# A change to a kernel

A Trainium2 kernel in raw Bass. Each change is traced through the code before it is run; then its result is given, and at the end why.

## The inputs

From the reference program:

~~~python
kernel_name = 'mk_gnn_ffn_d2_gnn_r8_8d4dd6'
~~~

The reference program's inputs, by name, type and shape:

~~~text
x: float32 [6250, 256]
src: int32 [206250]
dst: int32 [206250]
edge_attr_3: float32 [206250, 3]
L0_gnn_W: float32 [256, 256]
L0_gnn_a_src: float32 [8, 32]
L0_gnn_a_dst: float32 [8, 32]
L0_gnn_edge_W: float32 [256, 3]
L0_gnn_edge_b: float32 [256]
L0_gnn_bias: float32 [256]
L0_ffn_Wr: float32 [256, 8]
L0_ffn_br: float32 [8]
L0_ffn_ln_g: float32 [8, 256]
L0_ffn_ln_b: float32 [8, 256]
L0_ffn_W1: float32 [8, 256, 1024]
L0_ffn_b1: float32 [8, 1024]
L0_ffn_W2: float32 [8, 1024, 256]
L0_ffn_b2: float32 [8, 256]
L1_gnn_W: float32 [256, 256]
L1_gnn_attn_l: float32 [1, 8, 32]
L1_gnn_attn_r: float32 [1, 8, 32]
L1_gnn_bias: float32 [256]
L1_ffn_gate_w: float32 [256, 8]
L1_ffn_gate_b: float32 [8]
L1_ffn_w1: float32 [8, 256, 1024]
L1_ffn_b1: float32 [8, 1024]
L1_ffn_w2: float32 [8, 1024, 256]
L1_ffn_b2: float32 [8, 256]
~~~

## The kernel

This version passes the check below. Parts that the changes do not touch are left out, as marked.

~~~python
from contextlib import ExitStack
import numpy as np
import concourse.bass as bass
from concourse import mybir
F32 = mybir.dt.float32
BF16 = mybir.dt.bfloat16
I32 = mybir.dt.int32
ALU = mybir.AluOpType
ACT = mybir.ActivationFunctionType
AX_X = mybir.AxisListType.X
P = 128
N, D, E = 6250, 256, 206250
HEADS, DH = 8, 32
NT = -(-N // P)
NP = NT * P
EC = -(-E // P)
E_LAST = E - (P - 1) * EC
WIN = P // HEADS
STEP = 484
NI = -(-E // STEP)
IT = -(-NI // P)
MAXW = NI + -(-N // WIN)
WT = -(-(MAXW + 1) // P)
RB = 256
NR = P * EC // RB
CH = 4
CK = P
BE = CH * CK
# ... lines 29 to 38 stand in the diff
FLOOR = -1.0e20
EPS = 1e-5
ROW = D + HEADS
PAIRS = 9
K_ENC = PAIRS * 4
def semaphores(nc, ctx, prefix):
# ... lines 45 to 48 left out
    def sem(name):
        taken.append(nc.alloc_semaphore(prefix + name))
        return taken[-1]
    ctx.callback(retire)
    return sem
def hold(eng, sem, value, passed):
    eng.wait_ge(sem, value)
    eng.sem_inc(passed, 1)
def plan_phase(nc, io, dr):
    with ExitStack() as ctx:
        sb = lambda n, s, d: ctx.enter_context(nc.sbuf_tensor("pl_" + n, s, d))
        ps = lambda n, s: ctx.enter_context(nc.psum_tensor("pl_" + n, s, F32))
        sem = semaphores(nc, ctx, "pl_")
        dst_i = sb("dst_i", [P, EC], I32)
        src_i = sb("src_i", [P, EC], I32)
        dst_f = sb("dst_f", [P, EC], F32)
        pmax = sb("pmax", [P, EC], F32)
        smin = sb("smin", [P, EC], F32)
        attr = sb("attr", [P, EC, 3], F32)
# ... lines 68 to 75 stand in the diff
        allone = sb("allone", [P, P], F32)
        ends = sb("ends", [P, 4], F32)
        erow = sb("erow", [1, 4, P + 1], F32)
# ... lines 79 to 99 left out
        bwi = sb("bwi", [P, 2], I32)
        wi = sb("wi", [P, 1], I32)
        winb = sb("winb", [P, 3], F32)
        nbf = sb("nbf", [1, 4], F32)
        nbi = sb("nbi", [1, 4], I32)
        pt = ps("pt", [P, 512])
        pb = ps("pb", [P, 1024])
        pc = ps("pc", [P, 512])
# ... lines 108 to 114 stand in the diff
        s_wg = [sem(f"wg{k}") for k in range(4)]
        full = NI // P
        block = ctx.enter_context(nc.Block())
        @block.gpsimd
        def _(pool):
            nc.gpsimd.memset(ident[:, :], 0.0).then_inc(s_const, 1)
# ... lines 121 to 151 left out
            with pool.Fori(0, tiles) as u:
                hold(pool, s_bt, u * 2 + 1, s_go)
                pool.indirect_dma_start(winb[:, :], None, dr["win"][:, :],
                                        bass.IndirectOffsetOnAxis(wi[:, 0:1], 0)).then_inc(s_wq, 16)
        @block.sync
        def _(sp):
            sp.wait_ge(s_pad, 1)
            v = io["dst"]
            sp.dma_start(dst_i[0:P - 1, :], v[0:(P - 1) * EC].rearrange("(p e) -> p e", p=P - 1)).then_inc(s_in, 16)
            sp.dma_start(dst_i[P - 1:P, 0:E_LAST], v[(P - 1) * EC:E].rearrange("(p e) -> p e", p=1)).then_inc(s_in, 16)
            sp.wait_ge(s_pad, 3)
            v = io["edge_attr_3"]
            sp.dma_start(attr[0:P - 1, :, :], v[0:(P - 1) * EC, :].rearrange("(p e) c -> p e c", p=P - 1)).then_inc(s_attr, 16)
            sp.dma_start(attr[P - 1:P, 0:E_LAST, :], v[(P - 1) * EC:E, :].rearrange("(p e) c -> p e c", p=1)).then_inc(s_attr, 16)
            v = io["src"]
            sp.dma_start(src_i[0:P - 1, :], v[0:(P - 1) * EC].rearrange("(p e) -> p e", p=P - 1)).then_inc(s_bl, 16)
            sp.dma_start(src_i[P - 1:P, 0:E_LAST], v[(P - 1) * EC:E].rearrange("(p e) -> p e", p=1)).then_inc(s_bl, 16)
            sp.wait_ge(s_final, 1)
# ... lines 170 to 176 stand in the diff
                    left = dr["pmax"][(full * P + s) * STEP:E:STEP]
                    sp.dma_start(vg[0:left.shape[0], s, full:full + 1], left.rearrange("(p e) -> p e", e=1)).then_inc(s_grid, 16)
                for s, name in ((0, "pmax"), (1, "smin")):
# ... lines 180 to 188 stand in the diff
            sp.dma_start(dr["nblk"][:, :], nbi[0:1, :]).then_inc(s_tab, 16)
# ... lines 190 to 202 stand in the diff
                act.wait_ge(s_rest, i)
                nc.scalar.copy(part[:, i, :, :], rest[:, :, :]).then_inc(s_split, 1)
            act.wait_ge(s_pad, 7)
            act.wait_ge(s_split, 3)
            for i in range(3):
                for c in range(3):
                    act.dma_start(dr["attrp"][4 * i + c, 0:P * EC].rearrange("(p e) -> p e", p=P), part[:, i, c, :]).then_inc(s_tab, 16)
                act.dma_start(dr["attrp"][4 * i + 3, 0:P * EC].rearrange("(p e) -> p e", p=P),
                              ones[:, 0 if i == 0 else 1, :]).then_inc(s_tab, 16)
            act.dma_start(dr["attrp"][:, P * EC:EP], tail_b[:, :]).then_inc(s_tab, 16)
        @block.tensor
        def _(pe):
# ... lines 215 to 222 left out
            for s in range(2):
                for c in range(0, NR, 512):
                    mm = nc.tensor.matmul(pn[:, s, c:min(c + 512, NR)], allone[0:1, :], brow[0:1, s, c:min(c + 512, NR)],
# ... lines 226 to 230 left out
            for r in range(2):
                for t in range(IT):
                    mm = nc.tensor.matmul(pb[:, r * 512 + t * P:r * 512 + (t + 1) * P], iv[:, r, t:t + 1].to_broadcast([P, P]), ident[:, :],
# ... lines 234 to 236 left out
            for t in range(IT):
                mm = nc.tensor.matmul(pc[:, t * P:(t + 1) * P], iv[:, 2, t:t + 1].to_broadcast([P, P]), ident[:, :], start=True, stop=True)
# ... lines 239 to 243 left out
            for t in range(WT):
                mm = nc.tensor.matmul(pb[:, t * P:(t + 1) * P], cum[:, t:t + 1].to_broadcast([P, P]), ident[:, :],
# ... lines 246 to 248 left out
        def _(v):
            steps = [0]
# ... lines 251 to 262 left out
            nc.vector.memset(dst_i[:, :], PAD_DST).then_inc(s_pad, 1)
            nc.vector.memset(src_i[:, :], 0).then_inc(s_pad, 1)
            nc.vector.memset(attr[:, :, :], 0.0).then_inc(s_pad, 1)
            nc.vector.memset(tail_i[:, :], 0).then_inc(s_pad, 1)
            nc.vector.memset(tail_b[:, :], 0.0).then_inc(s_pad, 1)
# ... lines 268 to 273 stand in the diff
            done(nc.vector.tensor_tensor_scan(pmax[:, :], dst_f[:, :], dst_f[:, :], -1.0, ALU.max, ALU.max))
            done(nc.vector.tensor_tensor_scan(smin[:, ::-1], dst_f[:, ::-1], dst_f[:, ::-1], float(PAD_DST), ALU.min, ALU.min))
            done(nc.vector.tensor_copy(ends[:, 0:1], pmax[:, EC - 1:EC]))
# ... lines 277 to 378 left out
def node_phase(nc, io, dr, layer):
    first = layer == 0
    with ExitStack() as ctx:
        sb = lambda n, s, d: ctx.enter_context(nc.sbuf_tensor(f"n{layer}_" + n, s, d))
        ps = lambda n, s: ctx.enter_context(nc.psum_tensor(f"n{layer}_" + n, s, F32))
        sem = semaphores(nc, ctx, f"n{layer}_")
        U = 7
# ... lines 386 to 395 left out
        amask = sb("amask", [P, 2, HEADS], F32)
        amat = sb("amat", [P, 2, 2 * HEADS], F32)
        ident = sb("ident", [P, P], F32)
        ncol = sb("ncol", [P, NT], F32)
# ... lines 400 to 406 stand in the diff
        ps_h = ps("ps_h", [P, 2, 512])
        ps_t = ps("ps_t", [P, 2, 512])
        ps_a = ps("ps_a", [P, 2, 512])
        s_x = [sem(f"x{c}") for c in range(U)]
        s_w, s_const, s_zero, s_stat, s_var, s_std, s_xn, s_chain = (sem(n) for n in ("w", "const", "zero", "stat", "var", "std", "xn", "chain"))
        s_wt, s_wts, s_amat, s_xt, s_xts, s_h, s_hts, s_hrow, s_a, s_acp, s_pass, s_passp, s_xg, s_pa = (
            sem(n) for n in ("wt", "wts", "amat", "xt", "xts", "h", "hts", "hrow", "a", "acp", "pass", "passp", "xg", "pa"))
        s_st = [sem(f"st{k}") for k in range(U)]
        a_names = ("L0_gnn_a_src", "L0_gnn_a_dst") if first else ("L1_gnn_attn_l", "L1_gnn_attn_r")
        n_st = 16 * (3 if first else 2)
        slot = lambda k: k % 2
# ... lines 418 to 420 left out
        def _(sp):
# ... lines 422 to 426 left out
            for c in range(U):
                if first and c == U - 1:
# ... lines 429 to 431 left out
                    sp.dma_start(xs[0:N - (NT - 1) * P, NT - 1, :], io["x"][(NT - 1) * P:N, :]).then_inc(s_x[c], 16)
# ... lines 433 to 436 left out
            for k in range(U):
                sp.sem_inc(s_st[k], 16)
            with sp.Fori(0, NT // U) as i:
                for k in range(U):
                    hold(sp, s_hrow, i * U + (k + 3), s_pass)
                    hold(sp, s_acp, i * U + (k + 3), s_pass)
                    n0 = i * (U * P) + k * P
                    sp.dma_start(dr["table"][bass.ds(n0, P), :], row[:, k, :]).then_inc(s_st[k], 16)
# ... lines 445 to 451 stand in the diff
        def _(pool):
            nc.gpsimd.memset(ident[:, :], 0.0).then_inc(s_const, 1)
            nc.gpsimd.memset(amask[:, :, :], 1.0).then_inc(s_const, 1)
            pool.wait_ge(s_const, 2)
            nc.gpsimd.affine_select(out=ident[:, :], in_=ident[:, :], compare_op=ALU.not_equal, fill=1.0, base=0,
                                    pattern=[[-1, P]], channel_multiplier=1).then_inc(s_const, 1)
            nc.gpsimd.affine_select(out=amask[:, :, :], in_=amask[:, :, :], compare_op=ALU.is_ge, fill=0.0, base=0,
                                    pattern=[[P, 2], [-DH, HEADS]], channel_multiplier=1).then_inc(s_const, 1)
            pool.wait_ge(s_const, 4)
            nc.gpsimd.affine_select(out=amask[:, :, :], in_=amask[:, :, :], compare_op=ALU.is_ge, fill=0.0, base=DH - 1,
                                    pattern=[[-P, 2], [DH, HEADS]], channel_multiplier=-1).then_inc(s_const, 1)
# ... lines 463 to 465 left out
        def _(pe):
            pe.wait_ge(s_const, 6)
            pe.wait_ge(s_w, 48)
            if first:
                for o in range(2):
                    for i in range(2):
                        mm = nc.tensor.transpose(ps_x[:, i, o * P:(o + 1) * P], w_in[:, o, i * P:(i + 1) * P], ident[:, :])
# ... lines 473 to 475 left out
            def turn(i, k):
                hold(pe, s_xg, i * U + (k + 1), s_passp)
                hold(pe, s_xts, left(i, k), s_passp)
                for c in range(2):
                    mm = nc.tensor.transpose(ps_x[:, slot(k), c * P:(c + 1) * P], xg[:, k, c * P:(c + 1) * P], ident[:, :])
                mm.then_inc(s_xt, 1)
            def project(i, k):
# ... lines 483 to 485 left out
                for c in range(2):
                    nc.tensor.matmul(ps_h[:, slot(k), 0:D], xt[:, k, c, :], w[:, c, :], start=(c == 0), stop=(c == 1))
                for o in range(2):
                    for c in range(2):
                        mm = nc.tensor.matmul(ps_t[:, slot(k), o * P:(o + 1) * P], w[:, c, o * P:(o + 1) * P], xt[:, k, c, :],
                                              start=(c == 0), stop=(c == 1))
                mm.then_inc(s_h, 1)
            def logits(i, k):
# ... lines 494 to 500 stand in the diff
                turn(i, 1)
                for k in range(U):
# ... lines 503 to 509 left out
        def _(act):
            if first:
                act.wait_ge(s_wt, 1)
                nc.scalar.copy(w[:, :, :], ps_x[:, 0:2, 0:D]).then_inc(s_wts, 1)
# ... lines 514 to 536 left out
        def _(v):
            steps = [0]
# ... lines 539 to 562 left out
            v.sem_inc(s_var, 1)
            v.wait_ge(s_std, 1)
            done(nc.vector.reciprocal(rstd[:, :], std[:, :]))
            v.sem_inc(s_hts, 2)
            v.sem_inc(s_acp, 2)
            def normalise(i, k):
                t = i * U + k
                nc.vector.tensor_scalar(xg[:, k, :], xs[:, bass.ds(t, 1), :], mean[:, bass.ds(t, 1)], rstd[:, bass.ds(t, 1)],
                                        ALU.subtract, ALU.mult).then_inc(s_xg, 1)
# ... lines 572 to 578 stand in the diff
                nc.vector.tensor_copy(wcol[:, k, :, 1], ps_a[:, slot(k), HEADS:2 * HEADS])
                nc.vector.tensor_copy(row[:, k, D:ROW], ps_a[:, slot(k), 0:HEADS]).then_inc(s_acp, 1)
            with v.Fori(0, NT // U) as i:
# ... lines 582 to 588 left out
def edge_phase(nc, io, dr, layer):
    first = layer == 0
    with ExitStack() as ctx:
        sb = lambda n, s, d: ctx.enter_context(nc.sbuf_tensor(f"e{layer}_" + n, s, d))
        ps = lambda n, s: ctx.enter_context(nc.psum_tensor(f"e{layer}_" + n, s, F32))
        sem = semaphores(nc, ctx, f"e{layer}_")
        ident = sb("ident", [P, P], F32)
        hmask = sb("hmask", [P, 2, HEADS], F32)
        own_i = sb("own_i", [P, HEADS], I32)
        prow_i = sb("prow_i", [P, 1], I32)
        own = sb("own", [P, HEADS], F32)
# ... lines 600 to 608 stand in the diff
        encr = sb("encr", [P, 2, 2, BE], F32)
        bd = sb("bd", [P, 2, 2, P], F32)
        mask = sb("mask", [P, 2, BE], F32)
        x = sb("x", [P, BE], F32)
        z = sb("z", [P, BE], F32)
        lk = sb("lk", [P, 2, BE], F32)
        prob = sb("prob", [P, 2, BE], F32)
        pt = sb("pt", [P, 2, CH * P], F32)
        mx = sb("mx", [P, 4], F32)
        nmo = sb("nmo", [P, UN], F32)
        negm = sb("negm", [P, UN], F32)
        corr = sb("corr", [P, UN], F32)
        denb = sb("denb", [P, UN], F32)
        den = sb("den", [P, 3], F32)
        dia = sb("dia", [P, HEADS, DH], F32)
        dg = sb("dg", [P, DH], F32)
# ... lines 625 to 631 stand in the diff
        w_enc = sb("w_enc", [K_ENC, D], BF16)
        ps_e = ps("ps_e", [P, 2, 512])
        ps_s = ps("ps_s", [P, 2, 512])
        ps_t = ps("ps_t", [P, 2, 512])
        ps_o = ps("ps_o", [P, 2, 512])
        s_nb, s_const, s_w, s_wp, s_we, s_init = (sem(n) for n in ("nb", "const", "w", "wp", "we", "init"))
        s_load = [sem(f"load{k}") for k in range(UN)]
# ... lines 639 to 647 stand in the diff
            return eng.value_load(nbi[0:1, 0:1], min_val=1, max_val=MAXS)
        block = ctx.enter_context(nc.Block())
        @block.sync
        def _(sp):
            sp.dma_start(nbi[0:1, :], dr["nblk"][:, :]).then_inc(s_nb, 16)
            if first:
                with nc.allow_non_contiguous_dma(reason="a 256 x 3 matrix transposed, once"):
                    sp.dma_start(w_st[0:3, :], io["L0_gnn_edge_W"].rearrange("o c -> c o")).then_inc(s_w, 16)
                sp.dma_start(w_st[3:4, :], io["L0_gnn_edge_b"].rearrange("(a o) -> a o", a=1)).then_inc(s_w, 16)
                sp.wait_ge(s_wp, 1)
# ... lines 658 to 701 stand in the diff
            nc.gpsimd.memset(ident[:, :], 0.0).then_inc(s_const, 1)
            nc.gpsimd.memset(hmask[:, :, :], 1.0).then_inc(s_const, 1)
            pool.wait_ge(s_const, 2)
            nc.gpsimd.affine_select(out=ident[:, :], in_=ident[:, :], compare_op=ALU.not_equal, fill=1.0, base=0,
                                    pattern=[[-1, P]], channel_multiplier=1).then_inc(s_const, 1)
            nc.gpsimd.affine_select(out=hmask[:, :, :], in_=hmask[:, :, :], compare_op=ALU.is_ge, fill=0.0, base=0,
                                    pattern=[[P, 2], [-DH, HEADS]], channel_multiplier=1).then_inc(s_const, 1)
            pool.wait_ge(s_const, 4)
            nc.gpsimd.affine_select(out=hmask[:, :, :], in_=hmask[:, :, :], compare_op=ALU.is_ge, fill=0.0, base=DH - 1,
                                    pattern=[[-P, 2], [DH, HEADS]], channel_multiplier=-1).then_inc(s_const, 1)
# ... lines 712 to 726 stand in the diff
                    hold(pool, s_o, i * UN + (k + 2), s_pg)
                    gather(k, i + 1)
            for k in range(UN):
                hold(pool, s_rows[k], steps * (16 * CH) + 16 * CH, s_pg)
        @block.tensor
        def _(pe):
# ... lines 733 to 735 left out
            pe.sem_inc(s_o, 1)
# ... lines 737 to 742 left out
            def score(b, p):
# ... lines 744 to 751 left out
                for j in range(CH):
                    mm = nc.tensor.matmul(ps_s[:, p, j * CK:(j + 1) * CK], arep[0:CK, p, j, :, :].rearrange("p t h -> p (t h)"),
                                          ident[0:CK, 0:CK], start=not first, stop=True, skip_group_check=True)
                mm.then_inc(s_s, 1)
            def turn(b, p):
                hold(pe, s_exp, b + 1, s_pp)
                hold(pe, s_pt, b + 1, s_pp)
# ... lines 759 to 767 stand in the diff
                mm.then_inc(s_o, 1)
            def encs(b):
# ... lines 770 to 775 stand in the diff
            score(1, 1)
            encs(2)
            turn(0, 0)
            if not first:
                total(0, 0, 0)
            steps = steps_of(pe)
            with pe.Fori(0, steps) as i:
                for q in range(UN):
                    score(i * UN + (q + 2), q % 2)
                    if first:
# ... lines 786 to 792 stand in the diff
            if first:
                total(steps * UN, 0, 0)
            turn(steps * UN + 1, 1)
            total(steps * UN + 1, 1, 1)
        @block.scalar
        def _(act):
            act.sem_inc(s_relu, 1)
            act.sem_inc(s_pt, 1)
            def relu(b, p, half):
# ... lines 802 to 804 left out
                nc.scalar.activation(encr[:, p, half, :], ps_e[:, half, :], ACT.Relu).then_inc(s_relu, 1)
# ... lines 806 to 834 left out
            steps = steps_of(act)
# ... lines 836 to 846 left out
        def _(v):
# ... lines 848 to 858 left out
            if first:
# ... lines 860 to 862 left out
                nc.vector.tensor_tensor(w_rest[:, :], w_st[:, :], w_part[:, 0, :], ALU.subtract).then_inc(s_init, 1)
                v.wait_ge(s_init, 9)
                nc.vector.tensor_copy(w_part[:, 1, :], w_rest[:, :]).then_inc(s_init, 1)
                v.wait_ge(s_init, 10)
                nc.vector.tensor_tensor(w_rest[:, :], w_rest[:, :], w_part[:, 1, :], ALU.subtract).then_inc(s_init, 1)
                v.wait_ge(s_init, 11)
# ... lines 869 to 879 stand in the diff
            def counted(base):
                n = [0]
                def did(ins):
                    ins.then_inc(s_v, 1)
                    n[0] += 1
                    return base + n[0]
# ... lines 886 to 900 left out
            def sums_c(c_pos, k, did):
                need(c_pos)
                did(nc.vector.reciprocal(den[:, 2:3], den[:, 1:2]))
                return did(nc.vector.scalar_tensor_tensor(acc[:, :], acc[:, :], corr[:, k:k + 1], dg[:, :], ALU.mult, ALU.add))
            def sums_d(b, c_acc, k):
                need(c_acc)
                hold(v, s_out, b * 16 + 16, s_pv)
                nc.vector.tensor_scalar(res[:, k, :], acc[:, :], den[:, 2:3], None, ALU.mult).then_inc(s_fin, 1)
# ... lines 909 to 915 stand in the diff
                if inside:
                    c_den = sums_a(b - 2, p, kf, did)
                did(masks(kn, turns if k + 1 < UN else turns + 1, 1 - p))
                if inside:
                    c_pos = sums_b(c_den, did)
                else:
                    need(base)
                hold(v, s_s, b + 1, s_pv)
                nc.vector.tensor_tensor_reduce(
                    out=x[:, :], in0=ps_s[:, p, :], in1=mask[:, p, :], scale=1.0, scalar=3.0 * MASKED,
                    op0=ALU.add, op1=ALU.max, accum_out=mx[:, 0:1]).then_inc(s_a, 1)
                if inside:
                    c_acc = sums_c(c_pos, kf, did)
                if behind:
                    diagonal(kn, turns if k + 1 < UN else turns + 1, 1 - p)
                hold(v, s_a, b + 2, s_pv)
# ... lines 932 to 938 stand in the diff
                need(c_z)
                did(nc.vector.scalar_tensor_tensor(lk[:, p, :], x[:, :], wc[:, k, 1:2], z[:, :], ALU.add, ALU.max))
                need(c_lm)
# ... lines 942 to 951 stand in the diff
                diagonal(2, 0, 0)
            step(1, 1, 0, 1, 1 + SCO, False)
            steps = steps_of(v)
            before = 1 + 2 * SCO
# ... lines 956 to 962 stand in the diff
SUB = TB // P
EXP, FF = 8, 1024
FC = FF // P
DC = D // P
CAP = -(-(5 * N) // (4 * EXP))
# ... lines 968 to 971 left out
def ffn_phases(nc, io, dr, layer, src, out):
    first = layer == 0
# ... lines 974 to 981 left out
    with ExitStack() as outer:
# ... lines 983 to 988 left out
        with ExitStack() as ctx:
            sb = lambda n, s, d: ctx.enter_context(nc.sbuf_tensor(f"r{layer}_" + n, s, d))
            ps = lambda n, s: ctx.enter_context(nc.psum_tensor(f"r{layer}_" + n, s, F32))
            sem = semaphores(nc, ctx, f"r{layer}_")
# ... lines 993 to 998 left out
            ident = sb("ident", [P, P], F32)
# ... lines 1000 to 1026 left out
            s_w, s_const, s_zero, s_fill, s_sum, s_chain, s_stat, s_var, s_std, s_agu, s_xtn = (
                sem(n) for n in ("w", "const", "zero", "fill", "sum", "chain", "stat", "var", "std", "agu", "xtn"))
            s_xg, s_t, s_xT, s_l, s_lg, s_pick, s_cnt, s_slot, s_sc, s_pp, s_pa, s_pv, s_soft, s_exp, s_in = (
# ... lines 1030 to 1033 left out
            def _(sp):
                sp.wait_ge(s_zero, 2)
                for c in range(R):
                    rest = N - (NT - 1) * P
# ... lines 1038 to 1083 left out
            def _(pe):
                pe.wait_ge(s_const, 8)
                pe.wait_ge(s_w, 48)
                def turn(i, k):
                    hold(pe, s_xg, i * R + (k + 1), s_pp)
                    hold(pe, s_xT, i * R + (k + 1), s_pp)
                    for c in range(DC):
                        mm = nc.tensor.transpose(ps_x[:, pslot(k), c * P:(c + 1) * P], xg[:, k, c * P:(c + 1) * P], ident[:, :])
                    mm.then_inc(s_t, 1)
                def logits(i, k):
                    hold(pe, s_xT, i * R + (k + 3), s_pp)
                    for c in range(DC):
                        mm = nc.tensor.matmul(ps_l[:, bass.ds(i * R + k, 1), :], xT[:, k, c, :], wr[:, c, :], start=(c == 0), stop=(c == DC - 1))
# ... lines 1097 to 1123 left out
            def _(v):
                steps = [0]
# ... lines 1126 to 1139 left out
                for c in range(R):
                    v.wait_ge(s_x[c], 32 if first and c == R - 1 else 16)
                    v.wait_ge(s_ag[c % 2], 16 * (c // 2 + 1))
                    rows = xs[:, c * R:(c + 1) * R, :]
# ... lines 1144 to 1256 left out
        with ExitStack() as ctx:
            sb = lambda n, s, d: ctx.enter_context(nc.sbuf_tensor(f"x{layer}_" + n, s, d))
            ps = lambda n, s: ctx.enter_context(nc.psum_tensor(f"x{layer}_" + n, s, F32))
            sem = semaphores(nc, ctx, f"x{layer}_")
            ident = sb("ident", [P, P], F32)
# ... lines 1262 to 1269 left out
            hT = sb("hT", [P, 2, FC, TB], F32)
# ... lines 1271 to 1274 left out
            s_const, s_t, s_xT, s_h, s_act, s_y, s_yc, s_pp, s_pa, s_pv, s_ps = (
# ... lines 1276 to 1283 left out
            def _(sp):
                def load(b, k):
                    e = sp.value_load(tab_i[0:1, bass.ds(b, 1)], min_val=0, max_val=EXP - 1)
                    one = lambda name: io[name][bass.ds(e, 1)]
                    sp.dma_start(xin[:, k, :, :], xb[bass.ds(b * TB, TB), :].rearrange("(s p) d -> p s d", p=P)).then_inc(s_ldx[k], 16)
                    if first:
                        sp.dma_start(lng[:, k, :], one("L0_ffn_ln_g").rearrange("a (p c) -> (a p) c", c=DC)).then_inc(s_ldx[k], 16)
                        sp.dma_start(lnb[:, k, :], one("L0_ffn_ln_b").rearrange("a (p c) -> (a p) c", c=DC)).then_inc(s_ldx[k], 16)
                    sp.dma_start(w1[:, k, :, :], one(names["w1"]).rearrange("a (p c) f -> (a p) c f", c=DC)).then_inc(s_ldw[k], 16)
                    sp.dma_start(w2[:, k, :, :], one(names["w2"]).rearrange("a (p j) d -> (a p) j d", j=FC)).then_inc(s_ldw[k], 16)
                    sp.dma_start(b1[:, k, :], one(names["b1"]).rearrange("a (p j) -> (a p) j", j=FC)).then_inc(s_ldw[k], 16)
                    sp.dma_start(b2[:, k, :], one(names["b2"]).rearrange("a d -> (a d)").partition_broadcast(P)).then_inc(s_ldw[k], 16)
# ... lines 1296 to 1316 left out
            def _(pe):
                pe.wait_ge(s_const, 2)
                def turn(k):
                    for c in range(DC):
                        for s in range(SUB):
                            mm = nc.tensor.transpose(ps_x[:, c, s * P:(s + 1) * P],
# ... lines 1323 to 1327 left out
                with pe.Fori(0, pairs) as i:
                    for k in range(2):
                        hold(pe, s_ldw[k], i * n_ldw + n_ldw, s_pp)
                        hold(pe, s_xT, i * 2 + (k + 1), s_pp)
                        for j in range(FC):
                            hold(pe, s_act, i * (2 * FC) + (k * FC + j + 1), s_pp)
                            for c in range(DC):
                                mm = nc.tensor.matmul(ps_h[:, j % 4, 0:TB],
# ... lines 1336 to 1341 left out
                        for j in range(FC):
                            hold(pe, s_act, i * (2 * FC) + (k * FC + j + 5), s_pp)
                            for s in range(SUB):
                                mm = nc.tensor.matmul(ps_y[:, s, 0:D], hT[:, k, j, s * P:(s + 1) * P], w2[:, k, j, :],
# ... lines 1346 to 1358 left out
            def _(v):
# ... lines 1360 to 1371 left out
                with v.Fori(0, pairs) as i:
                    for k in range(2):
# ... lines 1374 to 1377 left out
                        for s in range(SUB):
                            ins = nc.vector.tensor_tensor(y[:, k, s, :], ps_y[:, s, 0:D], b2[:, k, :], ALU.add)
                        ins.then_inc(s_yc, 1)
        with ExitStack() as ctx:
            sb = lambda n, s, d: ctx.enter_context(nc.sbuf_tensor(f"c{layer}_" + n, s, d))
            sem = semaphores(nc, ctx, f"c{layer}_")
# ... lines 1384 to 1388 left out
            s_one, s_res, s_out, s_pv, s_ps, s_z, s_fl = (sem(n) for n in ("one", "res", "out", "pv", "ps", "z", "fl"))
# ... lines 1390 to 1399 left out
            def _(v):
# ... lines 1401 to 1403 left out
                with v.Fori(0, NT // R) as i:
                    for k in range(R):
                        t = i * R + k
                        row = xs[:, bass.ds(t, 1), :]
# ... lines 1408 to 1417 left out
                    if not first:
# ... lines 1419 to 1427 left out
                        rows = xs[:, bass.ds(i * R, R), :]
# ... lines 1429 to 1431 left out
            def _(sp):
                rest = N - (NT - 1) * P
# ... lines 1434 to 1438 left out
                if not first:
                    sp.dma_start(out[(NT - 1) * P:N, :], xs[0:rest, NT - 1, :]).then_inc(s_out, 16)
                sp.wait_ge(s_out, 16 * R + (0 if first else 16))
# ... lines 1442 to 1450 stand in the diff
    return dr
def build(nc, io, out):
    dr = scratch(nc)
# ... lines 1454 to 1464 left out
def kernel(**inputs):
# ... lines 1466 to 1469 left out
    for name in _INS:
        a = np.ascontiguousarray(inputs[name])
        arrays[f"in_{name}_dram"] = a
        io[name] = nc.dram_tensor(f"in_{name}_dram", a.shape, mybir.dt.from_np(a.dtype), kind="ExternalInput").ap()
# ... lines 1474 to 1477 left out
~~~

## The check

Each version is built for the chip and then run in the instruction-level simulator with its race detector on. The run must end, and the outputs must be finite and agree with the reference within bounds. A version can fail by a data race, a semaphore race, a deadlock, NaN or inf, wrong values, a read of memory that it has not written, or a refusal by the build. The simulator fills memory that was never written with NaN and refuses most reads of bytes that still belong to an earlier tile. The race detector takes semaphore waits and drains, with what follows from them, as order. Queue order serves between TensorE's matmuls and transposes, except in the row-tile case below; on another engine it does not order a compute instruction's write after an earlier compute instruction's read, whatever the distance. It also counts as data races, when nothing orders them, two engines on one PSUM bank and 32-partition quadrant, reads included; two matmuls from different row tiles of one tiling mode into one bank and quadrant; and two Pool instructions in which different Q7 cores both read or both write the same 16 partitions, the cores being counted from each operand's start partition. A wait on an engine's compute instruction covers its earlier compute instructions. Most reads of SBUF or PSUM bytes last written under another tensor's name are refused, padding included.

## Change 1, to the kernel above

~~~diff
--- before.py
+++ after.py
@@ -29,10 +29,10 @@
 UN = 6
 TAIL = BE * (UN + 10)
 EP = P * EC + TAIL
-MAXB = MAXW * (-(-E // BE)) + P * 2
-MAXB = -(-MAXB // P) * P
 LAG = 2
-TAB = 2 * UN + LAG
+AHEAD = 2
+HALF_UN = UN // 2
+MAXB = -(-(MAXW + E // BE + 4 * UN) // P) * P
 PARTS = 12
 PAD_DST = 100000
 MASKED = -1.0e30
@@ -68,8 +68,10 @@
         rest = sb("rest", [P, 3, EC], F32)
         part = sb("part", [P, 3, 3, EC], BF16)
         ones = sb("ones", [P, 2, EC], BF16)
-        tail_i = sb("tail_i", [2, TAIL], I32)
+        tail_i = sb("tail_i", [P, TAIL // P], I32)
+        tail_f = sb("tail_f", [P, TAIL // P], F32)
         tail_b = sb("tail_b", [PARTS, TAIL], BF16)
+        src_f = sb("src_f", [P, EC], F32)
         zpad = sb("zpad", [NP - N, D], F32)
         ident = sb("ident", [P, P], F32)
         upper = sb("upper", [P, P], F32)
@@ -108,7 +110,7 @@
         pn = ps("pn", [P, 2, 1024])
         s_in, s_attr, s_pad, s_const, s_pe, s_tab = (sem(n) for n in ("in", "attr", "pad", "const", "pe", "tab"))
         s_out, s_row, s_wq, s_bt, s_rix, s_zp = (sem(n) for n in ("out", "row", "wq", "bt", "rix", "zp"))
-        s_pass, s_split, s_rest, s_bl, s_grid = (sem(n) for n in ("pass", "split", "rest", "bl", "grid"))
+        s_pass, s_split, s_rest, s_bl, s_grid, s_srcf = (sem(n) for n in ("pass", "split", "rest", "bl", "grid", "srcf"))
         s_win, s_go, s_cp, s_step, s_chain, s_tile = (sem(n) for n in ("win", "go", "cp", "step", "chain", "tile"))
         s_ends, s_scan, s_final, s_iv, s_cumi, s_nb, s_cum, s_blk = (
             sem(n) for n in ("ends", "scan", "final", "iv", "cumi", "nb", "cum", "blk"))
@@ -170,7 +172,7 @@
             sp.dma_start(dr["pmax"].rearrange("(p e) -> p e", p=P), pmax[:, :]).then_inc(s_out, 16)
             sp.dma_start(dr["smin"].rearrange("(p e) -> p e", p=P), smin[:, :]).then_inc(s_out, 16)
             sp.wait_ge(s_out, 32)
-            sp.wait_ge(s_zp, 2)
+            sp.wait_ge(s_zp, 3)
             with nc.allow_non_contiguous_dma(reason="every STEP-th and every RB-th word of a sorted list, once"):
                 for s in range(2):
                     sp.dma_start(vg[:, s, 0:full], dr["pmax"][s * STEP:s * STEP + full * P * STEP:STEP].rearrange("(t p) -> p t", p=P)).then_inc(s_grid, 16)
@@ -180,9 +182,10 @@
                     sp.dma_start(brow[0:1, s, :], dr[name][RB - 1:P * EC:RB].rearrange("(a r) -> a r", a=1)).then_inc(s_grid, 16)
             sp.wait_ge(s_in, 32)
             sp.wait_ge(s_bl, 32)
-            for tile, name, r in ((dst_i, "dstp", 0), (src_i, "srcp", 1)):
+            sp.wait_ge(s_srcf, 1)
+            for tile, tail, name in ((dst_i, tail_i, "dstp"), (src_f, tail_f, "srcf")):
                 sp.dma_start(dr[name][0:P * EC].rearrange("(p e) -> p e", p=P), tile[:, :]).then_inc(s_tab, 16)
-                sp.dma_start(dr[name][P * EC:EP].rearrange("(p e) -> p e", p=1), tail_i[0:1, :]).then_inc(s_tab, 16)
+                sp.dma_start(dr[name][P * EC:EP].rearrange("(p e) -> p e", p=P), tail[:, :]).then_inc(s_tab, 16)
             sp.dma_start(dr["agg"][N:NP, :], zpad[:, :]).then_inc(s_tab, 16)
             sp.wait_ge(s_step, 1)
             sp.dma_start(dr["win"].rearrange("(t p) c -> p t c", p=P), win[:, :, :]).then_inc(s_win, 16)
@@ -190,13 +193,19 @@
             tiles = sp.value_load(nbi[0:1, 1:2], min_val=1, max_val=MAXB // P)
             with sp.Fori(0, tiles) as u:
                 hold(sp, s_bt, u * 2 + 2, s_pass)
-                sp.dma_start(dr["blk"][bass.ds(u * P, P), :], bwi[:, :]).then_inc(s_row, 16)
+                sp.dma_start(dr["blk"][bass.ds(u * P + AHEAD, P), 0:2], bwi[:, :]).then_inc(s_row, 16)
+                with nc.allow_non_contiguous_dma(reason="a column of the table of blocks"):
+                    sp.dma_start(dr["blk"][bass.ds(u * P + (AHEAD + UN + LAG), P), 2:3], bwi[:, 0:1]).then_inc(s_row, 16)
+                    sp.dma_start(dr["blk"][bass.ds(u * P, P), 3:4], bwi[:, 1:2]).then_inc(s_row, 16)
                 sp.dma_start(dr["blkf"][bass.ds(u * P, P), :], bw[:, 5:6]).then_inc(s_row, 16)
-                sp.wait_ge(s_row, u * 32 + 32)
+                sp.wait_ge(s_row, u * 64 + 64)
                 sp.sem_inc(s_blk, 1)
             sp.wait_ge(s_tab, 16 * (6 + 13))
         @block.scalar
         def _(act):
+            act.wait_ge(s_pad, 2)
+            act.wait_ge(s_bl, 32)
+            nc.scalar.copy(src_f[:, :], src_i[:, :]).then_inc(s_srcf, 1)
             act.wait_ge(s_attr, 32)
             nc.scalar.copy(part[:, 0, :, :], attr[:, :, :].rearrange("p e c -> p c e")).then_inc(s_split, 1)
             for i in range(1, 3):
@@ -268,6 +277,7 @@
             nc.vector.memset(ones[:, 0, :], 1.0).then_inc(s_pad, 1)
             nc.vector.memset(ones[:, 1, :], 0.0).then_inc(s_pad, 1)
             nc.vector.memset(zpad[:, :], 0.0).then_inc(s_zp, 1)
+            nc.vector.memset(tail_f[:, :], 0.0).then_inc(s_zp, 1)
             nc.vector.memset(vg[:, :, :], float(N)).then_inc(s_zp, 1)
             v.wait_ge(s_in, 32)
             done(nc.vector.tensor_copy(dst_f[:, :], dst_i[:, :]))
@@ -400,7 +410,7 @@
         eps = sb("eps", [P, 1], F32)
         xg = sb("xg", [P, U, D], F32)
         xt = sb("xt", [P, U, 2, P], F32)
-        ht = sb("ht", [P, U, 2, P], F32)
+        ht = sb("ht", [P, U, P, 2], F32)
         row = sb("row", [P, U, ROW], F32)
         wcol = sb("wcol", [P, U, HEADS, 2], F32)
         ps_x = ps("ps_x", [P, 2, 512])
@@ -445,7 +455,7 @@
                     sp.dma_start(dr["wcol"][bass.ds(n0, P), :], wcol[:, k, :, :].rearrange("p h c -> p (h c)")).then_inc(s_st[k], 16)
                     if first:
                         hold(sp, s_hts, i * U + (k + 3), s_pass)
-                        sp.dma_start(dr["hT"].rearrange("(c p) n -> p c n", p=P)[:, :, bass.ds(n0, P)], ht[:, k, :, :]).then_inc(s_st[k], 16)
+                        sp.dma_start(dr["hT"][:, bass.ds(n0 * 2, 2 * P)], ht[:, k, :, :].rearrange("p n c -> p (n c)")).then_inc(s_st[k], 16)
             for k in range(U):
                 sp.wait_ge(s_st[k], n_st * (NT // U) + 16)
         @block.gpsimd
@@ -494,7 +504,7 @@
                 hold(pe, s_hts, i * U + (k + 3), s_passp)
                 hold(pe, s_acp, left(i, k), s_passp)
                 for o in range(2):
-                    mm = nc.tensor.matmul(ps_a[:, slot(k), 0:2 * HEADS], ht[:, k, o, :], amat[:, o, :], start=(o == 0), stop=(o == 1))
+                    mm = nc.tensor.matmul(ps_a[:, slot(k), 0:2 * HEADS], ht[:, k, :, o], amat[:, o, :], start=(o == 0), stop=(o == 1))
                 mm.then_inc(s_a, 1)
             with pe.Fori(0, NT // U) as i:
                 turn(i, 0)
@@ -572,7 +582,7 @@
             def copy_ht(i, k):
                 hold(v, s_h, i * U + (k + 1), s_pass)
                 hold(v, s_st[k], i * n_st + 16, s_pass)
-                nc.vector.tensor_copy(ht[:, k, :, :], ps_t[:, slot(k), 0:D].rearrange("p (c n) -> p c n", c=2)).then_inc(s_hts, 1)
+                nc.vector.tensor_copy(ht[:, k, :, :], ps_t[:, slot(k), 0:D].rearrange("p (c n) -> p n c", c=2)).then_inc(s_hts, 1)
             def copy_a(i, k):
                 hold(v, s_a, i * U + (k + 1), s_pass)
                 nc.vector.tensor_copy(wcol[:, k, :, 0], ncol[:, bass.ds(i * U + k, 1)].to_broadcast([P, HEADS]))
@@ -600,9 +610,10 @@
         prow = sb("prow", [P, 1], F32)
         dstb = sb("dstb", [P, UN, BE], I32)
         idx = sb("idx", [P, UN, CH], I32)
+        idf = sb("idf", [HALF_UN * CH, 2, P], F32)
         wc = sb("wc", [P, UN, 2], F32)
-        nf = sb("nf", [P, UN], F32)
-        htw = sb("htw", [P, UN, 2, WIN], F32)
+        nf = sb("nf", [P, MAXB], F32)
+        htw = sb("htw", [P, UN, WIN, 2], F32)
         at = sb("at", [K_ENC, UN, BE], BF16)
         rows = sb("rows", [P, UN, CH, ROW], F32)
         arep = sb("arep", [P, 2, CH, WIN, HEADS], F32)
@@ -625,7 +636,7 @@
         acc = sb("acc", [P, DH], F32)
         res = sb("res", [P, UN, DH], F32)
         nbi = sb("nbi", [1, 4], I32)
-        tab = sb("tab", [1, TAB, 2], I32)
+        tab = sb("tab", [1, MAXB + UN + LAG + AHEAD, 4], I32)
         w_st = sb("w_st", [4, D], F32)
         w_rest = sb("w_rest", [4, D], F32)
         w_part = sb("w_part", [4, 3, D], BF16)
@@ -639,9 +650,10 @@
         s_rows = [sem(f"rows{k}") for k in range(UN)]
         s_enc, s_relu, s_bd, s_s, s_a, s_lk, s_exp, s_t, s_pt, s_o, s_fin, s_out = (
             sem(n) for n in ("enc", "relu", "bd", "s", "a", "lk", "exp", "t", "pt", "o", "fin", "out"))
-        s_rep, s_tab = sem("rep"), sem("tab")
+        s_rep, s_tab, s_nf, s_tr, s_ix = (sem(n) for n in ("rep", "tab", "nf", "tr", "ix"))
+        s_idf, s_ixd = ([sem(f"{n}{k}") for k in range(2)] for n in ("idf", "ixd"))
         s_v, s_pv, s_pp, s_pa, s_ps, s_pg = (sem(n) for n in ("v", "pv", "pp", "pa", "ps", "pg"))
-        n_load = 16 * (6 if first else 4)
+        n_load = 16 * (4 if first else 2)
         MAXS = MAXB // UN - 2
         def steps_of(eng):
             eng.wait_ge(s_nb, 16)
@@ -658,44 +670,91 @@
                 for k in range(3):
                     for i in range(3):
                         sp.dma_start(w_enc[12 * k + 4 * i:12 * k + 4 * i + 4, :], w_part[:, k, :]).then_inc(s_we, 16)
-            def fetch(step):
-                sp.dma_start(tab[0:1, :, :].rearrange("a r c -> a (r c)"),
-                             dr["blk"][bass.ds(step * UN, TAB), :].rearrange("(a r) c -> a (r c)", a=1)).then_inc(s_tab, 16)
-                hold(sp, s_tab, step * 16 + 16, s_ps)
-            def load(b, k, r):
-                n = sp.value_load(tab[0:1, r, 0:1], min_val=0, max_val=N)
-                e = sp.value_load(tab[0:1, r, 1:2], min_val=0, max_val=EP - BE)
-                with nc.allow_non_contiguous_dma(reason="a chunk holds consecutive edges, one to a partition"):
-                    sp.dma_start(idx[0:CK, k, :], dr["srcp"][bass.ds(e, BE)].rearrange("(j p) -> p j", j=CH)).then_inc(s_load[k], 16)
+            sp.dma_start(tab[0:1, :, :].rearrange("a r c -> a (r c)"), dr["blk"].rearrange("(a r) c -> a (r c)", a=1)).then_inc(s_tab, 16)
+            sp.dma_start(nf[:, :], dr["blkf"].rearrange("b c -> (b c)").partition_broadcast(P)).then_inc(s_nf, 16)
+            sp.wait_ge(s_tab, 16)
+            def entry(b):
+                _, (n, e, behind, ahead) = nc.values_load_multi_w_load_instructions(
+                    tab[0:1, (slice(b + AHEAD, b + AHEAD + 1) if isinstance(b, int) else bass.ds(b + AHEAD, 1)), 0:4],
+                    engines=[sp.engine], min_val=0, max_val=EP - BE)
+                n, behind = nc.s_assert_within(n, 0, N), nc.s_assert_within(behind, 0, N)
+                return n, e, behind, ahead
+            def load(k, n, e):
                 sp.dma_start(dstb[:, k, :], dr["dstp"][bass.ds(e, BE)].partition_broadcast(P)).then_inc(s_load[k], 16)
                 sp.dma_start(wc[:, k, :], dr["wcol"][bass.ds(n, WIN), :].rearrange("t (h c) -> (t h) c", c=2)).then_inc(s_load[k], 16)
-                sp.dma_start(nf[:, k:k + 1], dr["blkf"][bass.ds(b, 1), 0:1].rearrange("a c -> (a c)").partition_broadcast(P)).then_inc(s_load[k], 16)
                 if first:
                     sp.dma_start(at[:, k, :], dr["attrp"][:, bass.ds(e, BE)].unsqueeze(0).to_broadcast([3, PARTS, BE])).then_inc(s_load[k], 16)
-                    sp.dma_start(htw[:, k, :, :], dr["hT"].rearrange("(c p) n -> p c n", p=P)[:, :, bass.ds(n, WIN)]).then_inc(s_load[k], 16)
-            def store(b, k):
-                n = sp.value_load(tab[0:1, k, 0:1], min_val=0, max_val=N)
+                    sp.dma_start(htw[:, k, :, :].rearrange("p t c -> p (t c)"), dr["hT"][:, bass.ds(n * 2, 2 * WIN)]).then_inc(s_load[k], 16)
+            def sources(k, e):
+                half, r = k // HALF_UN, k % HALF_UN * CH
+                sp.dma_start(idf[r:r + CH, half, :], dr["srcf"][bass.ds(e, BE)].rearrange("(j p) -> j p", p=P)).then_inc(s_idf[half], 16)
+            def columns(gen, half):
+                w = HALF_UN * CH
+                return (idx[:, half * HALF_UN:(half + 1) * HALF_UN, :].rearrange("p k j -> p (k j)"),
+                        dr["idxT"][:, bass.ds(gen * (2 * w) + half * w, w)])
+            def keep_idx(gen, half):
+                hold(sp, s_ix, gen * 2 + (half + 1), s_ps)
+                tile, row = columns(gen, half)
+                sp.dma_start(row, tile).then_inc(s_ixd[half], 16)
+            def load_idx(gen, half):
+                tile, row = columns(gen, half)
+                sp.dma_start(tile, row).then_inc(s_ixd[half], 16)
+            def store(b, k, n):
                 hold(sp, s_out, b * 16 + 16 * UN, s_ps)
                 hold(sp, s_fin, b + 3, s_ps)
                 sp.dma_start(dr["agg"][bass.ds(n, WIN), :].rearrange("t (h c) -> (t h) c", c=DH), res[:, k, :]).then_inc(s_out, 16)
-            fetch(0)
+            if first:
+                for k in range(UN):
+                    n, e, _, _ = entry(k)
+                    sources(k, e)
+            else:
+                for half in range(2):
+                    load_idx(0, half)
             for k in range(UN):
-                load(k, k, k)
+                n, e, _, _ = entry(k)
+                load(k, n, e)
+            if first:
+                keep_idx(0, 0)
+                for k in range(UN, UN + LAG + AHEAD):
+                    hold(sp, s_tr, 1 if k - UN < HALF_UN else 2, s_ps)
+                    n, e, _, _ = entry(k)
+                    sources(k % UN, e)
             for k in range(LAG):
                 hold(sp, s_lk, k + 1, s_ps)
-                load(UN + k, k, UN + k)
+                n, e, _, _ = entry(UN + k)
+                load(k, n, e)
             sp.sem_inc(s_out, 16 * UN)
             steps = steps_of(sp)
             with sp.Fori(0, steps) as i:
                 for k in range(UN):
                     hold(sp, s_lk, i * UN + (k + LAG + 1), s_ps)
-                    load(i * UN + (UN + LAG + k), (k + LAG) % UN, UN + LAG + k)
-                    store(i * UN + k, k)
-                fetch(i + 1)
+                    n, e, behind, ahead = entry(i * UN + (UN + LAG + k))
+                    load((k + LAG) % UN, n, e)
+                    if first:
+                        slot = (k + LAG + AHEAD) % UN
+                        gen = 1 + (k + LAG + AHEAD) // UN
+                        hold(sp, s_tr, i * 2 + ((gen - 1) * 2 + slot // HALF_UN + 1), s_ps)
+                        sources(slot, ahead)
+                    store(i * UN + k, k, behind)
+                    if first and k == 0:
+                        keep_idx(i, 1)
+                    if first and k == HALF_UN:
+                        keep_idx(i + 1, 0)
+                    if not first and k == 0:
+                        load_idx(i + 1, 0)
+                    if not first and k == HALF_UN:
+                        load_idx(i + 1, 1)
+            if first:
+                keep_idx(steps, 1)
             for k in range(2):
-                store(steps * UN + k, k)
+                _, _, behind, _ = entry(steps * UN + (UN + LAG + k))
+                store(steps * UN + k, k, behind)
             for k in range(UN):
                 hold(sp, s_load[k], steps * n_load + n_load * (2 if k < LAG else 1), s_ps)
+            for half in range(2):
+                hold(sp, s_ixd[half], steps * 16 + 16, s_ps)
+                if first:
+                    hold(sp, s_idf[half], steps * (16 * HALF_UN) + 16 * (HALF_UN + (HALF_UN if half == 0 else 1)), s_ps)
             hold(sp, s_out, steps * (16 * UN) + 16 * (UN + 2), s_ps)
         @block.gpsimd
         def _(pool):
@@ -712,15 +771,17 @@
             nc.gpsimd.iota(prow_i[:, :], pattern=[[0, 1]], base=0, channel_multiplier=1).then_inc(s_const, 1)
             nc.gpsimd.iota(own_i[:, :], pattern=[[1, HEADS]], base=0, channel_multiplier=0).then_inc(s_const, 1)
             def gather(k, turns):
-                hold(pool, s_load[k], turns * n_load + n_load, s_pg)
+                half = k // HALF_UN
+                if k % HALF_UN == 0:
+                    if first:
+                        hold(pool, s_ix, turns * 2 + (half + 1), s_pg)
+                    else:
+                        hold(pool, s_ixd[half], turns * 16 + 16, s_pg)
                 for j in range(CH):
                     pool.indirect_dma_start(rows[0:CK, k, j, :], None, dr["table"][:, :],
                                             bass.IndirectOffsetOnAxis(idx[0:CK, k, j:j + 1], 0)).then_inc(s_rows[k], 16)
             for k in range(UN):
-                pool.wait_ge(s_load[k], n_load)
-                for j in range(CH):
-                    pool.indirect_dma_start(rows[0:CK, k, j, :], None, dr["table"][:, :],
-                                            bass.IndirectOffsetOnAxis(idx[0:CK, k, j:j + 1], 0)).then_inc(s_rows[k], 16)
+                gather(k, 0)
             steps = steps_of(pool)
             with pool.Fori(0, steps) as i:
                 for k in range(UN):
@@ -759,9 +820,15 @@
                 for j in range(CH):
                     mm = nc.tensor.transpose(ps_t[:, p, j * P:(j + 1) * P], prob[:, p, j * CK:(j + 1) * CK], ident[:, :])
                 mm.then_inc(s_t, 1)
-            def total(b, k, p):
+            def lists(gen, half, p, at_col):
+                hold(pe, s_idf[half], gen * (16 * HALF_UN) + 16 * HALF_UN, s_pp)
+                w = HALF_UN * CH
+                nc.tensor.transpose(ps_o[:, p, at_col:at_col + w], idf[:, half, :], ident[0:w, 0:w]).then_inc(s_tr, 1)
+            def total(b, k, p, turns=None):
                 hold(pe, s_pt, b + 2, s_pp)
                 hold(pe, s_fin, b + 1, s_pp)
+                if first and turns is not None and k % HALF_UN == 1:
+                    lists(turns + 1, k // HALF_UN, p, D)
                 for j in range(CH):
                     mm = nc.tensor.matmul(ps_o[:, p, 0:D], pt[0:CK, p, j * P:(j + 1) * P], rows[0:CK, k, j, 0:D],
                                           start=(j == 0), stop=(j == CH - 1))
@@ -770,6 +837,9 @@
                 for half in range(2):
                     if first:
                         enc(b, b, 0, half)
+            if first:
+                for half in range(2):
+                    lists(0, half, 0, D + half * HALF_UN * CH)
             encs(0)
             score(0, 0)
             encs(1)
@@ -786,7 +856,7 @@
                         enc(i * UN + (q + 3), (q + 3) % UN, i + (q + 3) // UN, 0)
                     turn(i * UN + (q + 1), (q + 1) % 2)
                     if first:
-                        total(i * UN + q, q, q % 2)
+                        total(i * UN + q, q, q % 2, i)
                         enc(i * UN + (q + 3), (q + 3) % UN, i + (q + 3) // UN, 1)
                     else:
                         total(i * UN + (q + 1), (q + 1) % UN, (q + 1) % 2)
@@ -869,11 +939,18 @@
                 nc.vector.tensor_copy(w_part[:, 2, :], w_rest[:, :]).then_inc(s_wp, 1)
             v.sem_inc(s_a, 1)
             v.sem_inc(s_fin, 2)
+            def take(gen, half, p, at_col):
+                hold(v, s_tr, gen * 2 + (half + 1), s_pv)
+                if not isinstance(gen, int):
+                    hold(v, s_ixd[half], gen * 16, s_pv)
+                w = HALF_UN * CH
+                nc.vector.tensor_copy(idx[:, half * HALF_UN:(half + 1) * HALF_UN, :].rearrange("p k j -> p (k j)"),
+                                      ps_o[:, p, at_col:at_col + w]).then_inc(s_ix, 1)
             def diagonal(k, turns, p):
                 hold(v, s_load[k], turns * n_load + n_load, s_pv)
                 for half in range(2):
                     ins = nc.vector.tensor_tensor(bd[:, p, half, :].rearrange("p (t h) -> p t h", h=HEADS),
-                                                  htw[:, k, half, :].unsqueeze(2).to_broadcast([P, WIN, HEADS]),
+                                                  htw[:, k, :, half].unsqueeze(2).to_broadcast([P, WIN, HEADS]),
                                                   hmask[:, half, :].unsqueeze(1).to_broadcast([P, WIN, HEADS]), ALU.mult)
                 ins.then_inc(s_bd, 1)
             FIN, SCO = 6, 6
@@ -909,7 +986,7 @@
             def finish(b, p, k, base):
                 _, did = counted(base)
                 sums_d(b, sums_c(sums_b(sums_a(b, p, k, did), did), k, did), k)
-            def step(b, k, turns, p, base, sums):
+            def step(b, k, turns, p, base, sums, gen=None):
                 n, did = counted(base)
                 kn, kp, kf = (k + 1) % UN, (k - 1) % UN, (k - 2) % UN
                 inside, behind = sums and not first, sums and first
@@ -932,7 +1009,7 @@
                 c_mx = did(nc.vector.tensor_scalar(mx[:, 1:2], mx[:, 0:1], wc[:, k, 1:2], -1.0, ALU.add, ALU.mult))
                 c_z = did(nc.vector.tensor_scalar(z[:, :], x[:, :], wc[:, k, 1:2], 0.2, ALU.add, ALU.mult))
                 need(c_mx)
-                did(nc.vector.tensor_tensor(nmo[:, k:k + 1], negm[:, kp:kp + 1], nf[:, k:k + 1], ALU.subtract))
+                did(nc.vector.tensor_tensor(nmo[:, k:k + 1], negm[:, kp:kp + 1], nf[:, (slice(b, b + 1) if isinstance(b, int) else bass.ds(b, 1))], ALU.subtract))
                 c_lm = did(nc.vector.scalar_tensor_tensor(mx[:, 2:3], mx[:, 1:2], 0.2, mx[:, 1:2], ALU.mult, ALU.min))
                 if inside:
                     sums_d(b - 2, c_acc, kf)
@@ -942,10 +1019,16 @@
                 nc.vector.scalar_tensor_tensor(negm[:, k:k + 1], mx[:, 2:3], -FLOOR, nmo[:, k:k + 1], ALU.min, ALU.min).then_inc(s_lk, 1)
                 assert n[0] == SCO + (FIN if inside else 0), n
                 if behind:
+                    if kf % HALF_UN == 1:
+                        hold(v, s_o, b, s_pv)
+                        take(gen, kf // HALF_UN, p, D)
                     finish(b - 2, p, kf, base + SCO)
             if first:
+                for half in range(2):
+                    take(0, half, 0, D + half * HALF_UN * CH)
                 diagonal(0, 0, 0)
                 diagonal(1, 0, 1)
+            v.wait_ge(s_nf, 16)
             masks(0, 0, 0).then_inc(s_v, 1)
             step(0, 0, 0, 0, 1, False)
             if first:
@@ -956,7 +1039,7 @@
             with v.Fori(0, steps) as i:
                 for q in range(UN):
                     step(i * UN + (q + 2), (q + 2) % UN, i + (q + 2) // UN, q % 2,
-                         i * (UN * (FIN + SCO)) + (q * (FIN + SCO) + before), True)
+                         i * (UN * (FIN + SCO)) + (q * (FIN + SCO) + before), True, i + 1)
             for q in range(2):
                 finish(steps * UN + q, q, q, steps * (UN * (FIN + SCO)) + (before + q * FIN))
 TB = 256
@@ -1442,9 +1525,9 @@
 def scratch(nc):
     dr = {}
     for name, shape, dt in (("pmax", [P * EC], F32), ("smin", [P * EC], F32), ("win", [WT * P, 3], F32), ("nblk", [1, 4], I32),
-                            ("dstp", [EP], I32), ("srcp", [EP], I32), ("attrp", [PARTS, EP], BF16),
-                            ("blk", [MAXB, 2], I32), ("blkf", [MAXB, 1], F32),
-                            ("table", [NP, ROW], F32), ("wcol", [NP, 2 * HEADS], F32), ("hT", [D, NP], F32),
+                            ("dstp", [EP], I32), ("srcf", [EP], F32), ("attrp", [PARTS, EP], BF16),
+                            ("blk", [MAXB + UN + LAG + AHEAD, 4], I32), ("blkf", [MAXB, 1], F32), ("idxT", [P, MAXB * CH], I32),
+                            ("table", [NP, ROW], F32), ("wcol", [NP, 2 * HEADS], F32), ("hT", [P, 2 * NP], F32),
                             ("agg", [NP, D], F32), ("x2", [NP, D], F32),
                             ("xb", [(max_blocks(2) + 4) * TB + 2 * P, D], F32), ("yb", [(max_blocks(2) + 4) * TB + 2 * P, D], F32)):
         dr[name] = nc.dram_tensor("sc_" + name, shape, dt).ap()
~~~

### Trace

1. Hunks in order.
- Constants: `MAXB` shrinks, `AHEAD` and `HALF_UN` are added.
- Plan phase: `tail_i` is reshaped; `tail_f`, `src_f`, `s_srcf` are new; `srcf` replaces `srcp`; `blk` becomes four columns at shifted rows, `s_row` counts 64 per tile.
- Node phase: `ht` and `hT` interleave the two halves.
- Edge phase tiles: `idf` is new, `nf` and `tab` hold whole tables, `htw` is interleaved; semaphores `s_nf`, `s_tr`, `s_ix`, `s_idf`, `s_ixd` are new, `n_load` is reduced.
- Edge sync queue: `fetch` goes; `entry`, `sources`, `keep_idx`, `load_idx` come.
- Pool: `gather` waits for indices instead of loads.
- Tensor: `lists` transposes `idf` into `ps_o`.
- Vector: `take` copies `ps_o` into `idx`; `nf` is indexed by block.
- Scratch: shapes follow, with `idxT` new.

2. Sizes. NI = 427, MAXW = 427 + 391 = 818, E // BE = 402, so 818 + 402 + 24 = 1244 rounds to MAXB = 1280. Blocks number at most the windows plus E // BE, 1220, so the bound leaves 60. `tab` is 1290 × 16 = 20640 bytes and `nf` 5120 per partition. The visible edge tiles sum to roughly 110 KiB against about 208 KiB usable, so space is not the issue. TAIL = 8192 gives 64 words per partition for both tails.

3. Plan inputs. Does ScalarE read `src_i` too early? `act.wait_ge(s_pad, 2)` covers its memset and `act.wait_ge(s_bl, 32)` both loads. The store waits on `s_srcf` 1, and `tail_f` is covered by `s_zp` 3, which counts three memsets. `s_tab` still gets 4 + 1 + 1 = 6 from this queue. These orders hold.

4. Plan rows. Per tile four DMAs add 64, matching `u * 64 + 64`. Columns 0:2, 2 and 3 are disjoint bytes. Column 2 starts at row AHEAD + UN + LAG = 10, so rows 0 to 9 of it are written by no printed line; likewise `blkf` beyond tiles × 128. The edge phase copies all of `blk` and `blkf`. Is the garbage consumed? `entry(0)` loads row 2, whose `behind` is unwritten, but it is discarded as `_`. `store` first uses entry(8), row 10, which holds block 0's node: correct. `nf` is only indexed by the block of a step. What remains is that `entry(0)` loads unwritten bytes into a register with bounds declared; whether the builder emits a runtime test for those bounds is not printed. This stays a real secondary suspicion.

5. Node phase. `ht[:, k, :, o]` is a step-2 stationary operand, dim 0 still the partitions, legal. The copy writes `p n c`, the store flattens it to 256 words at `n0 * 2`, and the edge load takes 32 words at `n * 2`, giving `htw[:, k, t, half]`. The layout agrees on both sides.

6. Load counts. First layer: `dstb`, `wc`, `at`, `htw`, four DMAs, n_load 64. Second: two, 32. `nf` has its own semaphore and `v.wait_ge(s_nf, 16)` stands before the first step. Counts agree.

7. `idf` reuse. Blocks 6, 7, 8 refill slots 0 to 2 after `s_tr` 1; block 9 refills slot 3 after `s_tr` 2. In the loop k = 0 fills slot 4 with gen 1, needing `i * 2 + 2`; k = 2 fills slot 0 with gen 2, needing `i * 2 + 3`. Each refill follows the transpose that read the half, and each half's semaphore gains 48 per generation, as `lists` expects.

8. Middle-trip `take`. When q = 1 PE runs `lists(i + 1, 0, 1, D)`, then the four matmuls of `total` in the same bank. Vector holds `s_o` at b before its copy. With initial 1, the total of block b - 2 raises `s_o` to b, so both the transpose and its following matmuls are over. The next PE write to that bank holds `s_fin`, raised after the copy by `finish`. The bank is protected both ways here.

9. The start-up lists. PE issues:
`for half in range(2): lists(0, half, 0, D + half * HALF_UN * CH)`
Both transposes go to `ps_o[:, 0, ...]`: half 0 at columns 256 to 267, half 1 at 268 to 279. Row p is 512 fp32, 2 KiB, so both lie in one bank, and the 128 output partitions reach all four quadrants. Each transpose increments `s_tr` on its own.
Vector issues `take(0, 0, 0, D)`, whose only wait is `hold(v, s_tr, gen * 2 + (half + 1), s_pv)`, value 1; gen is an int, so the `s_ixd` wait is skipped. Then it reads columns 256 to 267.
Does anything put the second transpose before or after that read? The second waits only for `s_idf[1]` at 48, fed by sync-queue loads of slots 3, 4, 5, issued before any wait on `s_tr` or `s_ix`. Vector's value 1 is met by the first transpose alone. PE waits for no `s_ix`. No chain therefore joins the half-0 read to the half-1 write.
Disjoint columns give no shelter: the Trainium skill's PSUM page says a TensorE write and a VectorE read collide by bank and quadrant, not by address. The check counts such a pair as a data race.

10. After it. `take(0, 1)` waits for 2, so it is behind both transposes. The first `total(0, 0, 0)` holds `s_fin` 1, already met by the initial 2, and `s_pt` 2, which passes through exp of block 0 and hence the Vector step after both takes, so that bank write is ordered. Only the pair in step 9 is open.

11. Layer 1 indices. `keep_idx` stores each half to `idxT` at gen × 24 + half × 12 and `load_idx` reads the same places; the last, `keep_idx(steps, 1)`, is waited by `steps * 16 + 16`. Refilling slots 0 to 2 at k = 0 follows `s_lk` of later blocks, whose scores needed those gathers. No further fault is visible.

12. Weighing. The unordered half-0 read and half-1 transpose in one bank follow from printed waits on every schedule, in layer 0 before the first score. The unwritten table entries of step 4 are loaded earlier, but their values are dropped, and a refusal there rests on unseen checking. The forecast is a data race on the `ps_o` bank; a refusal for unwritten bytes is the runner-up.

Verdict before the run: it fails with a data race (chance of passing: 10 in 100).

### Result

The version read memory that it had not written, or went out of bounds.

~~~text
RuntimeError: Attempt to read data for DRAM tensor sc_blk accessed memory that's partially uninitialized
~~~

## Trying a fix

The message refuses a read of `sc_blk` that reaches unwritten bytes; it gives no row or index. The edge phase now copies all of `dr["blk"]`, 1290 rows of 4 columns, into `tab`. The plan loop writes columns 0:2 from row 2, column 2 from row 10 and column 3 from row 0, for `tiles * P` rows. Rows 0 and 1 of columns 0:2, rows 0 to 9 of column 2 and the last ten rows of column 3 are never written, whatever `tiles` is. Step 4 discards the values too late: the DMA itself is refused. The whole copy of `dr["blkf"]` into `nf` has the same slip when `tiles` is below 10. Both tables need full initial contents, ordered before the loop; that keeps the single copies. Step 9's separate race is mended by giving each start-up half its own bank.

~~~diff
--- before.py
+++ after.py
@@ -111,5 +111,5 @@
         s_in, s_attr, s_pad, s_const, s_pe, s_tab = (sem(n) for n in ("in", "attr", "pad", "const", "pe", "tab"))
         s_out, s_row, s_wq, s_bt, s_rix, s_zp = (sem(n) for n in ("out", "row", "wq", "bt", "rix", "zp"))
-        s_pass, s_split, s_rest, s_bl, s_grid, s_srcf = (sem(n) for n in ("pass", "split", "rest", "bl", "grid", "srcf"))
+        s_pass, s_split, s_rest, s_bl, s_grid, s_srcf, s_blank = (sem(n) for n in ("pass", "split", "rest", "bl", "grid", "srcf", "blank"))
         s_win, s_go, s_cp, s_step, s_chain, s_tile = (sem(n) for n in ("win", "go", "cp", "step", "chain", "tile"))
         s_ends, s_scan, s_final, s_iv, s_cumi, s_nb, s_cum, s_blk = (
@@ -184,4 +184,7 @@
             sp.wait_ge(s_bl, 32)
             sp.wait_ge(s_srcf, 1)
+            sp.dma_start(dr["blk"][0:MAXB, :].rearrange("(p r) c -> p (r c)", p=P), tail_i[:, 0:MAXB // P * 4]).then_inc(s_blank, 16)
+            sp.dma_start(dr["blk"][MAXB:MAXB + UN + LAG + AHEAD, :], tail_i[0:UN + LAG + AHEAD, 0:4]).then_inc(s_blank, 16)
+            sp.dma_start(dr["blkf"].rearrange("(p r) c -> p (r c)", p=P), tail_f[:, 0:MAXB // P]).then_inc(s_blank, 16)
             for tile, tail, name in ((dst_i, tail_i, "dstp"), (src_f, tail_f, "srcf")):
                 sp.dma_start(dr[name][0:P * EC].rearrange("(p e) -> p e", p=P), tile[:, :]).then_inc(s_tab, 16)
@@ -192,4 +195,5 @@
             sp.dma_start(dr["nblk"][:, :], nbi[0:1, :]).then_inc(s_tab, 16)
             tiles = sp.value_load(nbi[0:1, 1:2], min_val=1, max_val=MAXB // P)
+            sp.wait_ge(s_blank, 48)
             with sp.Fori(0, tiles) as u:
                 hold(sp, s_bt, u * 2 + 2, s_pass)
@@ -840,5 +844,5 @@
             if first:
                 for half in range(2):
-                    lists(0, half, 0, D + half * HALF_UN * CH)
+                    lists(0, half, half, D)
             encs(0)
             score(0, 0)
@@ -1026,5 +1030,5 @@
             if first:
                 for half in range(2):
-                    take(0, half, 0, D + half * HALF_UN * CH)
+                    take(0, half, half, D)
                 diagonal(0, 0, 0)
                 diagonal(1, 0, 1)
~~~

The zero stores cover 1280 rows as 128 by 40 words, the last ten rows, and all 1280 words of `blkf`; `s_zp` 3 covers both zero tiles. The wait for 48 puts these writes before every table row. Zeros are valid nodes and edges for prefetched entries. The start-up halves now use two banks, and later bank writes follow both takes. One more semaphore is the small cost; faults hidden in the edge loop or in left-out lines remain the main risk. Chance of passing: 66 in 100.

The patched version passed the check.

The run confirms that defining `blk` before the table rows removes the refused read; it was not run on a chip. Besides the rows that the try lists, the last eight rows of columns `0:2` are unwritten for every tile count. The patch cures the fault and keeps the single copies and shifted columns, at the cost of three stores and one wait. The bank split met no failing run of its own, so no run shows that it was needed, and the `blkf` store was not tested alone either.

## Why change 1 failed

The deciding rule is the check's own: a DMA copy's read of memory not written fails, whether or not the value is used. Before the change both columns were stored from row `u * P`, and `fetch` read only `TAB` rows at a time.

Chip harm is unclear. The early `behind` words are dropped as `_`, but the tile count and what `s_assert_within` emits are not printed.

The trace in hindsight. Step 4 stood on the fault: "rows 0 to 9 of it are written by no printed line", and "The edge phase copies all of `blk`". It then asked "Is the garbage consumed?", as if a dropped value excused the read, and missed rows 0 and 1 and the last eight rows of columns `0:2` and the last ten rows of column 3. Step 12 repeated this, saying a refusal "rests on unseen checking", although the check as stated lists such a read and the copy precedes every `lists`.

Step 9's pair, two transposes and a half-0 copy in one `ps_o` bank, is likely a real race on the PSUM page's rule, but no run reached it. The patched version lacks it: `lists(0, half, half, D)` and `take(0, half, half, D)` give each half its own bank.

Step 10 cites `total(0, 0, 0)`, which stands under `if not first`. In the first layer the first total is `total(i * UN + q, q, q % 2, i)` in the loop; the `s_pt` ordering argument carries over.

To carry over. When windowed reads of a DRAM table become one copy of the whole table, or its columns are stored at shifted rows, list the written rows of each column against the full shape. Under this check an unwritten word fails at the copy, even if nothing uses its value.
